# A change to a kernel

A Trainium2 kernel in Tile for eight cores. Each change is traced through the code before it is run; then its result is given, and at the end why.

## The inputs

From the reference program:

~~~python
kernel_name = 'mk_conv_preact_d2_conv_nchw32_ba6612'
_drawn_inputs = setup_float32
def setup_float32(seed: int = 0):
    np.random.seed(seed)
    _w = jnp.asarray
    def _rec_inputs():
        import jax
        import jax.numpy as jnp
        _gk = jax.random.key(0)
        x = -0.0001546 + 1 * jax.random.normal(jax.random.fold_in(_gk, 1), (8, 32, 512, 512), jnp.float32)
        return x
    x = _rec_inputs()
    def _L0_conv_setup():
        import jax, jax.numpy as jnp
        import numpy as np
        from jax import lax
        S_X = 0.05
        S_W = 0.01
        S_OUT = 0.1
        QMIN, QMAX = (-128.0, 127.0)
        N, C_IN, H, W = (16, 32, 512, 512)
        C_OUT, KH, KW = (32, 3, 3)
        def _quantize(v, scale):
            return jnp.clip(jnp.round(v / scale), QMIN, QMAX)
        key = jax.random.key(0)
        kx, kw, kb = jax.random.split(key, 3)
        x = jax.random.normal(kx, (N, C_IN, H, W), dtype=jnp.float32)
        weight = jax.random.normal(kw, (C_OUT, C_IN, KH, KW), dtype=jnp.float32) * 0.02
        bias = jax.random.normal(kb, (C_OUT,), dtype=jnp.float32) * 0.1
        return {'x': x, 'weight': weight, 'bias': bias}
    _L0_conv_all = _L0_conv_setup()
    _L0_conv_in = {k: v for k, v in _L0_conv_all.items() if k in ('weight', 'bias', )}
    del _L0_conv_all
    def _L1_conv_setup():
        import jax, jax.numpy as jnp
        import numpy as np
        K = 5
        def _adaptive_pool_matrix(size: int, k: int) -> jnp.ndarray:
            P = np.zeros((k, size), np.float32)
            for i in range(k):
                s = i * size // k
                e = -(-(i + 1) * size // k)
                P[i, s:e] = 1.0 / (e - s)
            return jnp.asarray(P)
        key = jax.random.key(0)
        k1, k2, k3 = jax.random.split(key, 3)
        B, Cin, Cout, H, W = (8, 32, 32, 256, 256)
        x = jax.random.normal(k1, (B, Cin, H, W), jnp.float32)
        conv_w = jax.random.normal(k2, (Cout, Cin), jnp.float32) * (1.0 / np.sqrt(Cin))
        conv_b = jax.random.normal(k3, (Cout,), jnp.float32) * 0.01
        return {'x': x, 'conv_w': conv_w, 'conv_b': conv_b}
    _L1_conv_all = _L1_conv_setup()
    _L1_conv_in = {k: v for k, v in _L1_conv_all.items() if k in ('conv_w', 'conv_b', )}
    del _L1_conv_all
    return {
        "x": x,
        "L0_conv_weight": _L0_conv_in["weight"],
        "L0_conv_bias": _L0_conv_in["bias"],
        "L1_conv_conv_w": _L1_conv_in["conv_w"],
        "L1_conv_conv_b": _L1_conv_in["conv_b"],
    }
def setup_float32(seed=0):
    import zlib
    import numpy as np
    out = dict(_drawn_inputs(seed))
    spreads = {}
    factors = {}
    for name, (base, spread) in spreads.items():
        noise = np.random.default_rng([zlib.crc32(name.encode()), seed]).standard_normal(out[name].shape)
        drawn = base * np.exp(spread * noise) if base else spread * noise
        out[name] = jnp.asarray(drawn.astype(out[name].dtype))
    for name, factor in factors.items():
        out[name] = (out[name] * factor).astype(out[name].dtype)
    return out
def setup_inputs():
    return {k: jnp.asarray(v).astype(jnp.bfloat16) for k, v in setup_float32(0).items()}
~~~

## The kernel

This version passes the check below.

~~~python
import contextlib
import numpy as np
import ml_dtypes
import concourse.bass as bass
from concourse import mybir
from concourse.libnrt import PhysicalAddress, get_dma_mask_from_physical
A = mybir.AluOpType
AF = mybir.ActivationFunctionType
BF = mybir.dt.bfloat16
F32 = mybir.dt.float32
F16 = mybir.dt.float16
POOL = mybir.EngineType.Pool
SP = mybir.EngineType.SP
PE = mybir.EngineType.PE
ACT = mybir.EngineType.Activation
DVE = mybir.EngineType.DVE
AX = mybir.AxisListType.X
NS = 8
NR = 8
W = 512
RPC = 64
NJ = 17
OFS = 1536.0
XB = 4
RING = 12
NLAND = 3
LAG = 0
OB = 6
def input_shard_spec():
    return {}
def _win(k):
    return k * 512 // 5, -(-(k + 1) * 512 // 5)
def _rank_windows(rank):
    ws = [k for k in range(5) if _win(k)[0] < (rank + 1) * RPC and _win(k)[1] > rank * RPC]
    assert 1 <= len(ws) <= 2
    return ws
OVS = [((b * 512 // 5) % RPC + 2) // 4 for b in range(1, 5)]
def _constants():
    p = np.arange(128)
    r, c = p // 32, p % 32
    h, R, c8 = p // 64, (p % 64) // 8, p % 8
    k = {}
    k["dl"] = (c[:, None] == c[None, :]).astype(np.float32)
    cs = (c[:, None] == np.arange(32)[None, :]).astype(np.float32)
    k["cs"] = np.stack([cs, cs * (r >= 2)[:, None], cs * (r < 2)[:, None]], 1).astype(ml_dtypes.bfloat16)
    k["dg"] = (c[:, None] // 2 == c[None, :] // 2).astype(np.float32)
    sel = np.zeros((32, 4, 128), np.float32)
    for g in range(4):
        sel[g * 8 + c8, g, p] = 1
    k["sel"] = sel
    rw = np.zeros((NR, 128, NJ, 64), np.float32)
    ov = np.zeros((NR, 128, 4, 32), np.float32)
    map2 = np.zeros((NR, 12, 27), np.float32)
    hw2 = 1.0 / (2 * 512 * 512)
    for rank in range(NR):
        ws = _rank_windows(rank)
        for j in range(NJ):
            for rr in range(4):
                row = 4 * j - 2 + rr
                if not 0 <= row < RPC:
                    continue
                g = rank * RPC + row
                for ch in range(32):
                    for gi, kw in enumerate(ws):
                        if _win(kw)[0] <= g < _win(kw)[1]:
                            rw[rank, rr * 32 + ch, j, gi * 32 + ch] = 1
                    if sum(_win(kw)[0] <= g < _win(kw)[1] for kw in ws) == 2:
                        ov[rank, rr * 32 + ch, OVS.index(j), ch] = 1
        for gi, kh in enumerate(ws):
            for kw in range(5):
                area = (_win(kh)[1] - _win(kh)[0]) * (_win(kw)[1] - _win(kw)[0])
                map2[rank, gi * 5 + kw, (4 - kh) * 5 + kw] = 1.0 / area
        map2[rank, 10, 25] = hw2
        map2[rank, 11, 26] = hw2
    k["rw"] = np.concatenate([rw.reshape(NR, 128, -1), ov.reshape(NR, 128, -1)], 2).astype(ml_dtypes.bfloat16)
    k["map2"] = map2.reshape(NR * 12, 27)
    map1 = np.zeros((NR, 2, 2), np.float32)
    map1[:, 0, 0] = hw2
    map1[:, 1, 1] = hw2
    map1 = map1.reshape(NR * 2, 2)
    k["map1"] = map1
    mk = np.ones((NR, 128, 8), np.float32)
    mk[0, :64, 1] = 0
    mk[7, 64:, 2] = 0
    mk[0, :, 3] = 0
    mk[7, :, 4] = 0
    mk[0, (R < 2) & (h == 0), 5] = 0
    mk[7, (R >= 6) & (h == 1), 6] = 0
    k["mk"] = mk
    slo = np.zeros((128, 32, 4), np.float32)
    shi = np.zeros((128, 32, 4), np.float32)
    for pp in range(128):
        if r[pp] >= 2:
            slo[pp, c[pp], r[pp] - 2] = 1
        else:
            shi[pp, c[pp], r[pp] + 2] = 1
    k["slh"] = np.stack([slo.reshape(128, 128), shi.reshape(128, 128)], 1).astype(ml_dtypes.bfloat16)
    m8 = np.zeros((128, 8, 4), np.float32)
    rm = np.zeros((128, 2, 128), np.float32)
    for pp in range(128):
        for ro in range(4):
            if 0 <= R[pp] - ro < 5:
                m8[pp, c8[pp], ro] = 1
        for u in range(2):
            rm[:, u, pp] = (r + 4 * u == R[pp])
    k["m8"] = m8.astype(ml_dtypes.bfloat16)
    k["rm"] = rm.astype(ml_dtypes.bfloat16)
    wm = np.zeros((128, 2, 5), np.float32)
    wm[r % 2 == 0, 0] = 1
    wm[r % 2 == 1, 1] = 1
    k["wm"] = wm
    return k
def kernel(tc, ins, outs):
    nc = tc.nc
    x, out = ins["x"], outs[0]
    V, S, T, G = nc.vector, nc.scalar, nc.tensor, nc.gpsimd
    pid = nc.sync.partition_id()
    pida = nc.scalar.partition_id()
    pidg = nc.gpsimd.partition_id()
    groups = [list(range(8))]
    kc = {n: nc.inline_tensor(np.ascontiguousarray(a), name="c_" + n) for n, a in _constants().items()}
    with (
        tc.sbuf_pool(name="const", bufs=1) as cp,
        tc.sbuf_pool(name="xp", bufs=XB) as xp_,
        tc.sbuf_pool(name="work", bufs=2) as wk,
        tc.sbuf_pool(name="small", bufs=2) as sm,
        tc.psum_pool(name="psc", bufs=4) as psc,
        tc.psum_pool(name="pso", bufs=1) as pso,
        tc.psum_pool(name="psw", bufs=1) as psw,
        tc.psum_pool(name="pss", bufs=1) as pss,
        contextlib.ExitStack() as late,
    ):
        setup = contextlib.ExitStack()
        tp = setup.enter_context(tc.sbuf_pool(name="setup", bufs=1))
        st = {}
        def base_of(eng):
            return {id(nc.sync): pid, id(nc.scalar): pida, id(nc.gpsimd): pidg}[id(eng)] * RPC
        def load_x(n, parts, engs, rows=range(4)):
            if n not in st:
                st[n] = dict(xt=xp_.tile([128, NJ + 2, W], BF, name="xt"))
            xt = st[n]["xt"]
            step = 16 // parts
            for a in range(0, 16, step):
                for r in rows:
                    eng = engs[r % len(engs)]
                    own = x[n, :, bass.ds(base_of(eng), RPC), :].rearrange("c (j r) w -> r c j w", r=4)
                    j0 = (1 if r >= 2 else 2) + a
                    eng.dma_start(out=xt[32 * r:32 * r + 32, j0:j0 + step, :], in_=own[(r + 2) % 4][:, a:a + step, :])
            if 3 not in rows:
                return
            eng = engs[-1]
            base = base_of(eng)
            htop = ((base + 508) & 511).with_bounds(min_val=0, max_val=508)
            hbot = ((base + 64) & 511).with_bounds(min_val=0, max_val=508)
            top = x[n, :, bass.ds(htop, 4), :].rearrange("c r w -> r c w")
            bot = x[n, :, bass.ds(hbot, 4), :].rearrange("c r w -> r c w")
            eng.dma_start(out=xt[64:128, 0, :], in_=top[0:2])
            eng.dma_start(out=xt[0:64, 1, :], in_=top[2:4])
            eng.dma_start(out=xt[64:128, NJ, :], in_=bot[0:2])
            eng.dma_start(out=xt[0:64, NJ + 1, :], in_=bot[2:4])
        warm = cp.tile([1, 1], F32, name="warm")
        V.memset(warm[:], 1.0)
        S.activation(warm[:], warm[:], AF.Sqrt)
        load_x(0, 2, [nc.scalar, nc.sync])
        load_x(1, 2, [nc.sync])
        def cload(name, shape, dt, src=None, pool=cp):
            t = pool.tile(shape, dt, name="k_" + name)
            nc.gpsimd.dma_start(out=t[:], in_=kc[name][:] if src is None else src)
            return t
        w0b = tp.tile([32, 32, 9], BF, name="w0b")
        nc.gpsimd.dma_start(out=w0b[:], in_=ins["L0_conv_weight"][:].rearrange("o i a b -> o i (a b)"))
        cs = cload("cs", [128, 3, 32], BF)
        dl = cload("dl", [128, 128], F32)
        w1b = tp.tile([32, 32], BF, name="w1b")
        nc.gpsimd.dma_start(out=w1b[:], in_=ins["L1_conv_conv_w"][:])
        b01 = tp.tile([32, 2], BF, name="b01")
        nc.gpsimd.dma_start(out=b01[:, 0:1], in_=ins["L0_conv_bias"][:].rearrange("(o a) -> o a", a=1))
        nc.gpsimd.dma_start(out=b01[:, 1:2], in_=ins["L1_conv_conv_b"][:].rearrange("(o a) -> o a", a=1))
        dg = cload("dg", [128, 128], F32)
        map1 = cload("map1", [16, 2], F32)
        sel = cload("sel", [32, 4, 128], F32, None, tp)
        rm = cload("rm", [128, 2, 128], BF, None, tp)
        mk = cload("mk", [128, 8], F32, kc["mk"][bass.ds(pidg, 1), :, :].rearrange("a p f -> (a p) f"))
        map2 = cload("map2", [96, 27], F32)
        m8 = cload("m8", [128, 8, 4], BF)
        wm = cload("wm", [128, 2, 5], F32)
        slh = cload("slh", [128, 2, 128], BF)
        rw = cload("rw", [128, NJ * 64 + 128], BF, kc["rw"][bass.ds(pidg, 1), :, :].rearrange("a p m -> (a p) m"))
        wlo = cp.tile([128, 3, 32], F16, name="wlo")
        whi = cp.tile([128, 3, 32], F16, name="whi")
        bias2 = cp.tile([128, 1], F32, name="bias2")
        wfb = cp.tile([128, 4, 4, 8], F32, name="wfb")
        wtab = cp.tile([32, 4, 128], BF, name="wtab")
        wtr = cp.tile([128, 2, 4, 128], BF, name="wtr")
        X2 = [cp.tile([128, 40], BF, name=f"X{i}") for i in range(2)]
        bv = cp.tile([128, 4], F32, name="bv")
        def setup_l0(between):
            wq = tp.tile([32, 288], F32, name="wq")
            MG = 12582912.0
            V.tensor_scalar(wq[:], w0b[:].rearrange("o i t -> o (i t)"), 100.0, MG, A.mult, A.add)
            V.tensor_scalar(wq[:], wq[:], MG, -128.0, A.subtract, A.max)
            V.tensor_scalar(wq[:], wq[:], 127.0, None, A.min)
            sb3 = tp.tile([32, 3], F32, name="sb3")
            V.tensor_reduce(sb3[:, 0:1], wq[:], AX, A.add)
            V.tensor_copy(sb3[:, 1:3], b01[:])
            wq4 = tp.tile([32, 9, 4, 32], F32, name="wq4")
            for r in range(4):
                V.tensor_copy(wq4[:, :, r, :], wq[:].rearrange("o (i t) -> o t i", t=9))
            between()
            psx = psc.tile([128, 512], F32, name="pC")
            for t in range(9):
                T.matmul(psx[:, t * 32:(t + 1) * 32], wq4[:, t, :, :].rearrange("o r i -> o (r i)"), dl[0:32, 0:32], start=True, stop=True)
            for kh in range(3):
                V.tensor_copy(wlo[32 * kh:32 * kh + 32, :, :], psx[32 * kh:32 * kh + 32, kh * 96:kh * 96 + 96].rearrange("p (k o) -> p k o", k=3))
                V.tensor_copy(whi[32 * kh + 32:32 * kh + 64, :, :], psx[32 * kh + 32:32 * kh + 64, kh * 96:kh * 96 + 96].rearrange("p (k o) -> p k o", k=3))
            psx = psc.tile([128, 512], F32, name="pC")
            T.matmul(psx[:, 0:2], dl[0:32, :], sb3[:, 0:2], start=True, stop=True)
            btmp = tp.tile([128, 1], F32, name="btmp")
            V.tensor_scalar(btmp[:], psx[:, 0:1], -0.005 * OFS, OFS, A.mult, A.add)
            V.scalar_tensor_tensor(bias2[:], psx[:, 1:2], 10.0, btmp[:], A.mult, A.add)
            return sb3
        w1f4 = tp.tile([32, 4, 32], F32, name="w1f4")
        def setup_l1a():
            for r in range(4):
                V.tensor_copy(w1f4[:, r, :], w1b[:])
            psx = psc.tile([128, 512], F32, name="pC")
            T.matmul(psx[:, 0:32], w1f4[:].rearrange("o r i -> o (r i)"), dl[0:32, 0:32], start=True, stop=True)
            psy = psc.tile([128, 512], F32, name="pC")
            T.matmul(psy[:], w1f4[:].rearrange("o r i -> o (r i)"), sel[:].rearrange("o a p -> o (a p)"), start=True, stop=True)
            V.memset(wfb[:], 0.0)
            for t in X2:
                V.memset(t[:], 0.0)
            return psx, psy
        def setup_l1b(sb3, psx, psy):
            for r in range(4):
                V.tensor_copy(wfb[32 * r:32 * r + 32, :, r, :], psx[32 * r:32 * r + 32, 0:32].rearrange("p (g c) -> p g c", g=4))
            V.tensor_copy(wtab[:].rearrange("i a p -> i (a p)"), psy[0:32, :])
            for u in range(2):
                V.tensor_tensor(wtr[:, u, :, :], psy[:].rearrange("i (a p) -> i a p", a=4), rm[:, u, :].unsqueeze(1).to_broadcast([128, 4, 128]), A.mult)
            ps = pss.tile([128, 512], F32, name="pS")
            for g in range(4):
                T.matmul(ps[:, g:g + 1], sel[:, g, :], sb3[:, 2:3], start=True, stop=True)
            V.tensor_copy(bv[:], ps[:, 0:4])
        V.memset(wlo[:], 0.0)
        V.memset(whi[:], 0.0)
        Lt = cp.tile([128, RING, 516], F16, name="Lt")
        Qt = cp.tile([128, RING, 516], F16, name="Qt")
        for t in (Lt, Qt):
            G.memset(t[:, :, 0:1], OFS)
            G.memset(t[:, :, 513:514], OFS)
        NF = 8
        Ft = [cp.tile([128, 516], BF, name=f"F{i}") for i in range(NF)]
        for t in Ft:
            G.memset(t[:, 0:2], 0.0)
            G.memset(t[:, 514:516], 0.0)
        sxw = cp.tile([128, 12], F32, name="sxw")
        sxt = cp.tile([128, 12], F32, name="sxt")
        G.memset(sxw[:], 0.0)
        G.memset(sxt[:], 0.0)
        sqs = cp.tile([128, 6], F32, name="sqs")
        junk = cp.tile([128, 4, W], BF, name="junk")
        CH = [(1, 3), (3, 7), (7, 11), (11, 15), (15, 16)]
        SG = [0, 5, 9, 13, 17, 19]
        VB = 5
        def square(xt, dst, c0, c):
            if c < 0:
                S.activation(junk[64:128, 0, :], xt[64:128, 1, :], AF.Square, accum_out=dst[64:128, c0:c0 + 1])
                S.activation(junk[0:64, 0, :], xt[0:64, NJ, :], AF.Square, accum_out=dst[0:64, c0:c0 + 1])
            else:
                a, b = CH[c]
                S.activation(junk[:, 0:b - a, :], xt[:, a + 1:b + 1, :], AF.Square, accum_out=dst[:, c0 + 1 + c:c0 + 2 + c])
        gate = cp.tile([128, 1], F32, name="gate")
        ev1 = cp.tile([16, 128], F32, name="ev1")
        ev2 = cp.tile([96, 128], F32, name="ev2")
        def gather(key, ev, pay):
            with tc.collective(replica_groups=groups, shared_outs=[ev[:]], sems=3, stream="ag" + key) as cc:
                inc = cc.remote_dma_broadcast_einops(ev[:], pay, remote_sem=cc.sems[0], repeat="R p f -> S (R p) f")
                cc.wait_inc(cc.sems[0], inc, acquire=[ev[:]])
        def new_s8(n):
            d = st[n]
            if "s8" not in d:
                d["s8"] = sm.tile([128, 12], F32, name="s8")
                V.memset(d["s8"][:, 0:6], 0.0)
        def total_half(n, k):
            xt = st[n]["xt"]
            new_s8(n)
            pT = psc.tile([128, 512], F32, name="pC")
            jobs = [(0, j + 1) for j in (range(1, 9) if k == 0 else range(9, 16))]
            total_mm(xt, pT, jobs if k == 0 else jobs + [(1, 1), (2, NJ)], True, True)
            V.tensor_reduce(st[n]["s8"][:, k:k + 1], pT[:], AX, A.add)
        def total_mm(xt, pT, jobs, first, last):
            for z, (u, j) in enumerate(jobs):
                T.matmul(pT[32 * (z % 4):32 * (z % 4) + 32, :], cs[:, u, :], xt[:, j, :],
                         start=first and z < 4, stop=last and z >= len(jobs) - 4, tile_position=(0, 32 * (z % 4)))
        def total_pe(n, c):
            d = st[n]
            xt = d["xt"]
            if "pT" not in d:
                d["pT"] = pso.tile([128, 512], F32, name=f"pO{n % 2}")
                new_s8(n)
            jobs = {1: [(0, j + 1) for j in range(1, 9)], 4: [(0, j + 1) for j in range(9, 16)] + [(1, 1), (2, NJ)]}
            if c in jobs:
                total_mm(xt, d["pT"], jobs[c] if c == 1 else jobs[4], c == 1, c == 4)
        def stats1_sq(n, c, dv=False):
            d = st[n]
            xt = d["xt"]
            if dv:
                a, b = CH[c]
                xs = xt[:, a + 1:b + 1, :]
                junkv = wk.tile([128, VB, W], BF, name="v")
                V.scalar_tensor_tensor(junkv[:, 0:b - a, :], xs, 1.0, xs, A.mult, A.mult, accum_out=d["s8"][:, 7 + c:8 + c])
            else:
                square(xt, d["s8"], 6, c)
        def stats1_send(n):
            d = st[n]
            s8 = d["s8"]
            if "pT" in d:
                V.tensor_reduce(s8[:, 0:1], d["pT"][:], AX, A.add)
            s2 = sm.tile([128, 2], F32, name="s2")
            V.tensor_reduce(s2[:], s8[:].rearrange("p (a b) -> p a b", a=2), AX, A.add)
            ps = pss.tile([128, 512], F32, name="pS")
            T.matmul(ps[0:2, 0:128], s2[:], dg[:], start=True, stop=True)
            pay = sm.tile([2, 128], F32, name="pay1")
            V.tensor_copy(pay[:], ps[0:2, 0:128])
            gather("1", ev1, pay[:])
        def stats1_var(n):
            ps = pss.tile([128, 512], F32, name="pS")
            T.matmul(ps[:, 0:2], ev1[:], map1[:], start=True, stop=True)
            q = st[n]["q"] = sm.tile([128, 16], F32, name="q1")
            variance(ps, 0, q, 1e-5)
        def stats1_recv(n):
            q = st[n]["q"]
            V.reciprocal(q[:, 1:2], q[:, 1:2])
            V.tensor_scalar(q[:, 2:3], q[:, 1:2], 20.0, None, A.mult)
            V.tensor_scalar(q[:, 3:4], q[:, 0:1], q[:, 2:3], None, A.mult)
            V.tensor_scalar(q[:, 4:9], mk[:, 0:5], q[:, 2:3], None, A.mult)
            V.tensor_scalar(q[:, 9:14], mk[:, 0:5], q[:, 3:4], OFS, A.mult, A.subtract)
        def root(q):
            S.activation(q[:, 1:2], q[:, 1:2], AF.Sqrt)
        def variance(ps, c, q, eps):
            V.tensor_copy(q[:, 0:2], ps[:, c:c + 2])
            V.scalar_tensor_tensor(q[:, 1:2], q[:, 0:1], q[:, 0:1], q[:, 1:2], A.mult, A.subtract)
            V.tensor_scalar(q[:, 1:2], q[:, 1:2], -1.0, eps, A.mult, A.add)
        def quant(n, c, move=False):
            d = st[n]
            xt, q = d["xt"], d["q"]
            a, b = SG[c], SG[c + 1]
            def clip(dst, s0, s1, o, p0, p1, q0, q1):
                while s0 < s1:
                    t = (s0 - o) % RING
                    e = min(s0 + 4, s1, s0 + RING - t)
                    V.tensor_scalar(dst[q0:q1, t:t + e - s0, 1:513], v[p0:p1, s0 - a:e - a, :], OFS - 128.0, OFS + 127.0, A.max, A.min)
                    s0 = e
            v = wk.tile([128, VB, W], F16, name="v")
            for s0, s1, k, p0, p1 in ((0, 1, 3, 64, 128), (1, 2, 1, 0, 128), (2, 17, 0, 0, 128), (17, 18, 2, 0, 128), (18, 19, 4, 0, 64)):
                lo, hi = max(s0, a), min(s1, b)
                if lo < hi:
                    V.tensor_scalar(v[p0:p1, lo - a:hi - a, :], xt[p0:p1, lo:hi, :], q[p0:p1, 4 + k:5 + k], q[p0:p1, 9 + k:10 + k], A.mult, A.subtract)
            clip(Lt, max(1, a), min(18, b), 1, 0, 128, 0, 128)
            if move:
                lo, hi = max(1, a), min(18, b)
                while lo < hi:
                    tl, th = (lo - 1) % RING, lo % RING
                    e = min(hi, lo + RING - tl, lo + RING - th)
                    nc.sync.dma_start(out=Qt[0:64, th:th + e - lo, 1:513], in_=Lt[64:128, tl:tl + e - lo, 1:513])
                    nc.sync.dma_start(out=Qt[64:128, tl:tl + e - lo, 1:513], in_=Lt[0:64, tl:tl + e - lo, 1:513])
                    lo = e
                if b > 18:
                    clip(Qt, 18, b, 1, 0, 64, 64, 128)
                return
            clip(Qt, a, min(18, b), 0, 64, 128, 0, 64)
            clip(Qt, max(1, a), b, 1, 0, 64, 64, 128)
        def blocks(c):
            return (SG[c] - 2 if c else 0), SG[c + 1] - 2
        def conv(n, j):
            d = st[n]
            c = [c for c in range(5) if blocks(c)[0] <= j < blocks(c)[1]][0]
            if ("v2", c) not in d:
                d["v2", c] = wk.tile([128, 4, W], F16, name="v2")
            ps = psc.tile([128, 512], F32, name="pC")
            for kx in range(3):
                f = dict(start=kx == 0, stop=kx == 2)
                T.matmul(ps[0:32, :], whi[:, kx, :], Qt[:, j % RING, kx:kx + 512], tile_position=(0, 0), **f)
                T.matmul(ps[32:64, :], wlo[:, kx, :], Lt[:, j % RING, kx:kx + 512], tile_position=(0, 32), **f)
                T.matmul(ps[64:96, :], whi[:, kx, :], Lt[:, j % RING, kx:kx + 512], tile_position=(0, 64), **f)
                T.matmul(ps[96:128, :], wlo[:, kx, :], Qt[:, (j + 1) % RING, kx:kx + 512], tile_position=(0, 96), **f)
            S.activation(d["v2", c][:, j - blocks(c)[0], :], ps[:], AF.Identity, bias=bias2[:], scale=0.005)
        def addx(n, c):
            d = st[n]
            xt = d["xt"]
            j0, j1 = blocks(c)
            vv = d["v2", c][:, 0:j1 - j0, :]
            V.tensor_scalar(vv, vv, OFS - 128.0, OFS + 127.0, A.max, A.min)
            V.tensor_scalar(vv, vv, OFS, 0.1, A.subtract, A.mult)
            xs = xt[:, j0 + 1:j1 + 1, :]
            V.tensor_tensor(xs, xs, vv, A.add)
            if j0 == 0:
                V.tensor_scalar(xt[:, 1, :], xt[:, 1, :], mk[:, 1:2], None, A.mult)
            if j1 == NJ:
                V.tensor_scalar(xt[:, NJ, :], xt[:, NJ, :], mk[:, 2:3], None, A.mult)
        def stats2_part(n, c):
            d = st[n]
            xt = d["xt"]
            if c == 0:
                d["pW"] = psw.tile([128, 512], F32, name="pW")
            for j in range(*blocks(c)):
                o = 64 * (j % 2)
                T.matmul(d["pW"][o:o + 64, :], rw[:, 64 * j:64 * j + 64], xt[:, j + 1, :], start=j < 2, stop=j >= NJ - 2, tile_position=(0, o))
            square(xt, sqs, 0, c)
            if c == 4:
                square(xt, sqs, 0, -1)
        def stats2_sum(n):
            d = st[n]
            psW, xt = d["pW"], d["xt"]
            pv = psc.tile([128, 512], F32, name="pC")
            for k, j in enumerate(OVS):
                T.matmul(pv[32 * k:32 * k + 32, :], rw[:, NJ * 64 + 32 * k:NJ * 64 + 32 * k + 32], xt[:, j + 1, :], start=True, stop=True, tile_position=(0, 32 * k))
            tw = sm.tile([128, 5], F32, name="tw")
            def wv(off, n_, ln):
                a = psW[:, off:off + ln]
                return bass.AP(a.tensor, a.offset, [list(a.ap[0]), [102, n_], [1, ln]])
            V.tensor_reduce(tw[:, 0:2], wv(0, 2, 103), AX, A.add)
            V.tensor_reduce(tw[:, 2:3], wv(204, 1, 104), AX, A.add)
            V.tensor_reduce(tw[:, 3:5], wv(307, 2, 103), AX, A.add)
            tot = sm.tile([128, 2], F32, name="tot")
            V.tensor_reduce(tot[:, 0:1], psW[:], AX, A.add)
            V.tensor_reduce(tot[:, 1:2], pv[:], AX, A.add)
            V.tensor_tensor(sxt[:, 10:11], tot[:, 0:1], tot[:, 1:2], A.subtract)
            for gi in range(2):
                V.tensor_tensor(sxw[:, 5 * gi:5 * gi + 5], tw[:], wm[:, gi, :], A.mult)
            V.tensor_reduce(sxt[:, 11:12], sqs[:], AX, A.add)
        def stats2_send(n):
            ps = pss.tile([128, 512], F32, name="pS")
            T.matmul(ps[0:12, 0:128], sxw[:], dl[:], start=True, stop=False)
            T.matmul(ps[0:12, 0:128], sxt[:], dg[:], start=False, stop=True)
            pay = sm.tile([12, 128], F32, name="pay2")
            V.tensor_copy(pay[:], ps[0:12, 0:128])
            gather("2", ev2, pay[:])
        def stats2_var(n):
            d = st[n]
            ps = d["ps2"] = pss.tile([128, 512], F32, name="pS")
            T.matmul(ps[:, 0:27], ev2[:], map2[:], start=True, stop=True)
            q = d["q2"] = sm.tile([128, 4], F32, name="q2")
            variance(ps, 25, q, 1e-5)
        def stats2_recv(n):
            d = st[n]
            ps, q = d["ps2"], d["q2"]
            V.reciprocal(q[:, 1:2], q[:, 1:2])
            X = X2[n % 2]
            xb = sm.tile([32, 1], F32, name="xb")
            xb2 = sm.tile([32, 2], BF, name="xb2")
            for r in range(4):
                b0, b1 = 32 * r, 32 * r + 32
                V.tensor_scalar(X[b0:b1, 5 * r:5 * r + 25], ps[b0:b1, 0:25], q[b0:b1, 0:1], q[b0:b1, 1:2], A.subtract, A.mult)
            V.tensor_scalar(xb[:], q[0:32, 0:1], q[0:32, 1:2], -1.0, A.mult, A.mult)
            V.tensor_copy(xb2[:, 0:1], xb[:])
            V.tensor_tensor(xb2[:, 1:2], xb[:], xb2[:, 0:1], A.subtract)
            wf = sm.tile([128, 128], BF, name="wf")
            V.tensor_scalar(wf[:], wfb[:].rearrange("p g r c -> p (g r c)"), q[:, 1:2], None, A.mult)
            d["X"], d["xb"], d["wf"] = X, xb2, wf
        def stats2_filters(n):
            d = st[n]
            X, xb = d["X"], d["xb"]
            ps = pss.tile([128, 512], F32, name="pS")
            for g in range(4):
                for k in range(2):
                    T.matmul(ps[:, 128 + g:129 + g], wtab[:, g, :], xb[:, k:k + 1], start=k == 0, stop=k == 1)
            for g in range(4):
                T.matmul(ps[:, g * 32:g * 32 + 20], wtr[:, 0, g, :], X[:, 20:40], start=True, stop=False)
                T.matmul(ps[:, g * 32:g * 32 + 20], wtr[:, 1, g, :], X[:, 0:20], start=False, stop=True)
            tt = sm.tile([128, 4, 20], BF, name="tt")
            fb = sm.tile([128, 4, 3], F32, name="fb")
            V.tensor_tensor(fb[:, :, 1], ps[:, 128:132], bv[:], A.add)
            V.tensor_scalar(fb[:, :, 0], fb[:, :, 1], mk[:, 5:6], None, A.mult)
            V.tensor_scalar(fb[:, :, 2], fb[:, :, 1], mk[:, 6:7], None, A.mult)
            V.tensor_tensor(tt[:], ps[:, 0:128].rearrange("p (g f) -> p g f", g=4)[:, :, 0:20], bv[:].unsqueeze(2).to_broadcast([128, 4, 20]), A.add)
            wd = sm.tile([128, 4, 5, 32], BF, name="wd")
            for g in range(4):
                V.tensor_tensor(
                    wd[:, g, :, :].rearrange("p x (c r) -> p x c r", c=8),
                    m8[:].unsqueeze(1).to_broadcast([128, 5, 8, 4]),
                    tt[:, g, :].rearrange("p (r x) -> p x r", r=4).unsqueeze(2).to_broadcast([128, 5, 8, 4]),
                    A.mult)
            d.update(fb=fb, wd=wd)
        fcnt = [0]
        def conv1(n, i, mid):
            d = st[n]
            xt, wf, fb, wd = d["xt"], d["wf"], d["fb"], d["wd"]
            kv = 0 if i == 0 else 2 if i == 7 else 1
            F = []
            po = []
            def residual(t):
                for g in range(4):
                    for h in range(2):
                        u = t ^ h
                        k0 = 64 * (1 - u)
                        T.matmul(po[h][32 * g:32 * g + 32, :], slh[k0:k0 + 64, u, 32 * g:32 * g + 32], xt[k0:k0 + 64, i + 8 * h + 1 + u, :],
                                 start=t == 0, stop=t == 1, tile_position=(k0, 32 * g))
            for g in range(4):
                if g == 2:
                    po += [pso.tile([128, 512], F32, name=f"pO{h}") for h in range(2)]
                    residual(0)
                ps = psc.tile([128, 512], F32, name="pC")
                for h in range(2):
                    for u in range(2):
                        pp = 64 * h + 32 * u
                        T.matmul(ps[pp:pp + 32, :], wf[:, 32 * g:32 * g + 32], xt[:, i + 8 * h + 1 + u, :], start=True, stop=True, tile_position=(0, pp))
                f = Ft[fcnt[0] % NF]
                fcnt[0] += 1
                S.activation(f[:, 2:514], ps[:], AF.Identity, bias=fb[:, g, kv:kv + 1], scale=1.0)
                F.append(f)
                if g in mid:
                    mid[g]()
            for dx in range(5):
                for g in (2, 3, 0, 1):
                    for h in range(2):
                        T.matmul(po[h][32 * g:32 * g + 32, :], wd[64 * h:64 * h + 64, g, dx, :], F[g][64 * h:64 * h + 64, dx:dx + 512],
                                 start=False, stop=False, tile_position=(64 * h, 32 * g))
            residual(1)
            return po
        def finish_pair(n, i, po):
            o = op_.tile([128, 2, W], BF, name="o")
            for h in range(2):
                V.tensor_copy(o[:, h, :], po[h][:])
            pend.append((n, i, o))
        scnt = [0]
        def send():
            n, i, o = pend.pop(0)
            land = lp.tile([128, 7, 2, W], BF, name="land")
            stream = f"out{scnt[0] % NLAND}"
            scnt[0] += 1
            k = scnt[0]
            with tc.collective(replica_groups=groups, shared_outs=[land[:]], sems=2, stream=stream, alternate_barrier_sems=True) as cc:
                for arm in tc.SwitchCoreId([POOL], n=128):
                    rk = arm.logical % 8
                    here = int(arm) % 128
                    chip = here // 8 * 8
                    if rk == 0:
                        cc.wait_entry_barrier(synchronizes=[land[:]])
                        cc.wait_inc(cc.sems[1], 16 * (NR - 1), acquire=[land[:]])
                    else:
                        [dst] = [chip + j for j in range(8)
                                 if PhysicalAddress.from_phys(chip + j, node_id=arm.node_id_4).to_logical() == arm.logical - rk]
                        pa = PhysicalAddress.from_phys(dst, node_id=arm.node_id_4)
                        mask = get_dma_mask_from_physical(here, dst)
                        parts = 16 // bin(mask).count("1")
                        for a in range(0, 2, 2 // parts):
                            e = a + 2 // parts
                            cc.remote_dma(land[:, rk - 1, a:e, :], o[:, a:e, :], remote_sem=cc.sems[1], pid=pa.pnc, routing_id=pa.rid,
                                          dma_engine_mask=mask, local_sem=cc.sems[0])
                        cc.wait_inc(cc.sems[0], 16, acquire_for_writing=[o[:]], block_collective=k > 8 * NS - 8)
            with tc.If(pid == 0):
                for h in range(2):
                    r0 = 4 * i + 32 * h
                    nc.sync.dma_start(out=out[n, :, r0:r0 + 4, :].rearrange("c r w -> c (r w)"), in_=o[:, h, :])
                dv = out[n].rearrange("c (m i r) w -> i r c m w", i=8, r=4)
                for r in range(4):
                    nc.sync.dma_start(out=dv[i, r, :, 2:2 * NR, :], in_=land[r::4, :, :, :].rearrange("c k b w -> c (k b) w"))
        pend = []
        with tc.manual_schedule(engines={PE, ACT, DVE, POOL, SP}):
            def first():
                for c in range(5):
                    total_pe(0, c)
                for c in (1, 2, 4, -1):
                    stats1_sq(0, c)
                for c in (0, 3):
                    stats1_sq(0, c, True)
                stats1_send(0)
            sb3 = setup_l0(first)
            psxy = setup_l1a()
            new_s8(1)
            for c in (0, 1, 2, 3, 4, -1):
                stats1_sq(1, c)
            stats1_var(0)
            root(st[0]["q"])
            stats1_recv(0)
            nc.sync.dma_start(out=gate[:], in_=st[0]["q"][:, 0:1])
            load_x(2, 1, [nc.sync])
            quant(0, 0)
            quant(0, 1)
            setup_l1b(sb3, *psxy)
            setup.close()
            lp = late.enter_context(tc.sbuf_pool(name="land", bufs=NLAND))
            op_ = late.enter_context(tc.sbuf_pool(name="ob", bufs=OB))
            for c in range(5):
                for j in range(*blocks(c)):
                    conv(0, j)
                if c + 2 < 5:
                    quant(0, c + 2, True)
                addx(0, c)
                if c:
                    stats2_part(0, c - 1)
                if c == 0:
                    for k in range(5):
                        total_pe(1, k)
                    stats1_send(1)
                if c == 3:
                    stats1_var(1)
                if c == 4:
                    root(st[1]["q"])
            load_x(3, 1, [nc.sync])
            stats2_part(0, 4)
            stats2_sum(0)
            stats1_recv(1)
            stats2_send(0)
            new_s8(2)
            quant(1, 0)
            for c in (-1, 0, 1):
                stats1_sq(2, c)
            total_half(2, 0)
            for j in range(3):
                conv(1, j)
            quant(1, 1)
            stats2_var(0)
            root(st[0]["q2"])
            stats2_recv(0)
            stats2_filters(0)
            for j in range(3, 5):
                conv(1, j)
            addx(1, 0)
            total_half(2, 1)
            quant(1, 2)
            for n in range(NS):
                m, p, e = n + 1, n + 2, n + 3
                A0, C0, D0 = m < NS, p < NS, e < NS
                KM = {0: [5, 6], 1: [7, 8, 9], 2: [10, 11, 12, 13], 3: [14, 15, 16]}
                KP = {6: [0, 1], 7: [2, 3, 4]}
                QM = {1: 3, 2: 4}
                AM = {2: [1], 3: [2], 4: [4]}
                for i in range(8):
                    after = [(m, 0)] if A0 and i == 0 else []
                    if A0:
                        for c in AM.get(i, []):
                            addx(m, c)
                            after.append((m, c))
                        if i in QM:
                            quant(m, QM[i])
                    if C0:
                        if i == 6:
                            quant(p, 1)
                    ks = [(m, k) for k in KM.get(i, [])] if A0 else []
                    ks += [(p, k) for k in KP.get(i, [])] if C0 else []
                    def mid1(i=i, ks=ks):
                        for k in ks[:1] if len(ks) > 1 else []:
                            conv(*k)
                        if A0 and i == 5:
                            stats2_send(m)
                        if C0 and i == 5:
                            quant(p, 0)
                        if C0 and i == 4:
                            stats1_var(p)
                    def mid3(i=i, ks=ks):
                        for k in ks[1:] or ks:
                            conv(*k)
                        if D0 and i in (5, 6):
                            total_half(e, i - 5)
                        if C0 and i == 4:
                            root(st[p]["q"])
                        if A0 and i == 6:
                            stats2_var(m)
                        if A0 and i == 7:
                            stats2_filters(m)
                        if C0 and i == 2:
                            stats1_send(p)
                    po = conv1(n, i, {1: mid1, 3: mid3})
                    if A0 and i == 3:
                        late3 = [(m, 3)]
                    elif A0 and i == 4:
                        after = late3 + after
                    for a in after:
                        stats2_part(*a)
                    if A0 and i == 3:
                        addx(m, 3)
                    finish_pair(n, i, po)
                    if C0 and i == 7:
                        addx(p, 0)
                    if A0 and i == 4:
                        stats2_sum(m)
                    if C0 and i == 4:
                        stats1_recv(p)
                    if D0 and i in (5, 6, 7):
                        new_s8(e)
                        for c in {5: [-1, 0], 6: [1], 7: [2]}[i]:
                            stats1_sq(e, c)
                    if A0 and i == 6:
                        root(st[m]["q2"])
                        stats2_recv(m)
                    if D0 and n and i < 2:
                        load_x(e, 1, [nc.sync], [2 * i, 2 * i + 1])
                    if C0:
                        if i in (0, 1):
                            stats1_sq(p, 3 + i, i == 0)
                        if n == 0 and i == 0:
                            stats1_sq(p, 2)
                    while len(pend) > LAG:
                        send()
                if C0:
                    quant(p, 2)
            while pend:
                send()
~~~

## The check

Each version is built for the chip and then run in the instruction-level simulator with its race detector on. The run must end, and the outputs must be finite and agree with the reference within bounds. A version can fail by a data race, a semaphore race, a deadlock, NaN or inf, wrong values, a read of memory that it has not written, or a refusal by the build. The simulator fills memory that was never written with NaN and refuses most reads of bytes that still belong to an earlier tile. Tile gives a tile its slot at its first write; tiles of one tag take their slots in the order in which the code first writes them, while other ready work may be reordered; a deadlock over slots is found when the kernel is built.

## Change 1, to the kernel above

~~~diff
--- before.py
+++ after.py
@@ -23,9 +23,10 @@
 OFS = 1536.0
 XB = 4
 RING = 12
-NLAND = 3
+NLAND = 4
 LAG = 0
-OB = 6
+OB = 3
+TAIL = 7
 def input_shard_spec():
     return {}
 def _win(k):
@@ -248,7 +249,7 @@
         for t in (Lt, Qt):
             G.memset(t[:, :, 0:1], OFS)
             G.memset(t[:, :, 513:514], OFS)
-        NF = 8
+        NF = 7
         Ft = [cp.tile([128, 516], BF, name=f"F{i}") for i in range(NF)]
         for t in Ft:
             G.memset(t[:, 0:2], 0.0)
@@ -518,10 +519,16 @@
                                  start=False, stop=False, tile_position=(64 * h, 32 * g))
             residual(1)
             return po
+        def own_rows(n, i, o):
+            for h in range(2):
+                r0 = 4 * i + 32 * h
+                nc.sync.dma_start(out=out[n, :, r0:r0 + 4, :].rearrange("c r w -> c (r w)"), in_=o[:, h, :])
         def finish_pair(n, i, po):
             o = op_.tile([128, 2, W], BF, name="o")
             for h in range(2):
                 V.tensor_copy(o[:, h, :], po[h][:])
+            if n < TAIL:
+                own_rows(n, i, o)
             pend.append((n, i, o))
         scnt = [0]
         def send():
@@ -550,12 +557,13 @@
                                           dma_engine_mask=mask, local_sem=cc.sems[0])
                         cc.wait_inc(cc.sems[0], 16, acquire_for_writing=[o[:]], block_collective=k > 8 * NS - 8)
             with tc.If(pid == 0):
-                for h in range(2):
-                    r0 = 4 * i + 32 * h
-                    nc.sync.dma_start(out=out[n, :, r0:r0 + 4, :].rearrange("c r w -> c (r w)"), in_=o[:, h, :])
+                if n >= TAIL:
+                    own_rows(n, i, o)
                 dv = out[n].rearrange("c (m i r) w -> i r c m w", i=8, r=4)
                 for r in range(4):
-                    nc.sync.dma_start(out=dv[i, r, :, 2:2 * NR, :], in_=land[r::4, :, :, :].rearrange("c k b w -> c (k b) w"))
+                    lv = land[r::4, :, :, :].rearrange("c k b w -> c (k b) w")
+                    for a, e in ((0, 14),) if n >= TAIL else ((0, 7), (7, 14)):
+                        nc.sync.dma_start(out=dv[i, r, :, 2 + a:2 + e, :], in_=lv[:, a:e, :])
         pend = []
         with tc.manual_schedule(engines={PE, ACT, DVE, POOL, SP}):
             def first():
~~~

### Trace

1. The hunks, in order.
 - Constants: `NLAND` 3 to 4 (tag `land`, streams `out0` to `out3`), `OB` 6 to 3 (tag `o`), new `TAIL = 7`.
 - `NF` 8 to 7: the fixed tiles `F0` to `F6`, and `fcnt[0] % NF`.
 - New `own_rows`: two SP DMAs from `o` to `out`. `finish_pair` calls it for `n < 7`, outside any `If`.
 - `send`: inside `tc.If(pid == 0)`, `own_rows` runs only for `n >= 7`; each `land` store becomes two of 7 row groups for `n < 7` and stays one of 14 otherwise.

2. Does SBUF still fit? The Trainium skill's SBUF page puts usable space at about 208 KiB per partition.
 - `const`: `warm` 4, `cs` 192, `dl` and `dg` 1024, `map1` 8, `mk` 32, `map2` 108, `m8` 64, `wm` 40, `slh` 512, `rw` 2432, `wlo`+`whi` 384, `bias2` 4, `wfb` 512, `wtab` 1024, `wtr` 2048, `X2` 160, `bv` 16. That is 8564.
 - `Lt`+`Qt` are 2·12·516·2 = 24768; seven `F` are 7224; `sxw`, `sxt`, `sqs` 120; `junk` 4096; `gate`, `ev1`, `ev2` 1028. `const` totals 45800.
 - `xp`: 19·512·2 = 19456, times 4 = 77824. `work`: 2·(5120+4096) = 18432. `small`: 2·2940 = 5880.
 - `land`: 7·2·512·2 = 14336, times 4 = 57344. `ob`: 3·2048 = 6144.
 - Sum: 45800+77824+18432+5880+57344+6144 = 211424. Rounding each tile to 32 B adds 408 in `const` (of which 168 for the `F` tiles) and 328 in `small`, giving 212160. That leaves 832 B. An eighth `F` (1056 rounded) would not have fitted, so the cut in `NF` is what pays for the fourth `land`. The `setup` pool is closed before `land` and `ob` open and is smaller than their 63488 B. The sum fits, narrowly.

3. Does a ring of seven `F` tiles overwrite one still being read? Pair 0 writes F0 to F3; pair 1 writes F4, F5, F6, F0; pair 2 writes F1 to F4; pair 63 starts at 252 % 7 = 0 and writes F0 to F3. In pair 1 the ACT write of F0 at g=3 must follow the 5·2 matmuls of pair 0 that read `F[0]`. `Ft` tiles are ordinary tracked tiles, so that WAR edge is generated. Could it close a cycle? Those matmuls stand earlier in PE order than pair 1's g=3 matmuls, and they wait only on pair 0's activations, earlier on ACT. The edge points backward in program order. Within one pair four consecutive indices modulo 7 are distinct. Columns 0:2 and 514:516 are zeroed for every one of the seven, and the activation touches only `f[:, 2:514]`.

4. Three `o` slots. With `LAG = 0`, each `finish_pair` is followed by `while len(pend) > LAG: send()`, so at most one entry is pending. Pair 0 takes slot 0, pair 1 slot 1, pair 2 slot 2; pair 3 writes slot 0 again and needs the reads of pair 0's `o` finished: the two `own_rows` DMAs and the remote DMA. The latter is covered by `cc.wait_inc(cc.sems[0], 16, acquire_for_writing=[o[:]], ...)`; the former are ordinary DMA reads that Tile tracks. At pair 63 the slot is 0, last used by pair 60. All the releasers were issued before the new `tensor_copy`, so nothing later in program order is needed to free a slot.

5. Does the new pairing of slot and stream confuse the local semaphore? Formerly an `o` slot recurred after 6 sends while its stream recurred after 3, so further sends on the same stream fell in between. Now the slot recurs after 3 and the stream after 4. The wait for send k belongs before the DVE write at k+3; send k+4, the next on that stream, reads an `o` that DVE writes after that. The wait thus comes ahead of the next send on that stream. `block_collective=k > 8 * NS - 8` covers sends 57 to 64, more than the last three `o` and the last four streams.

6. `land` and its streams. `scnt[0] % NLAND` gives out0, out1, out2, out3, out0; the tag has four slots first written in the same order and freed by SP stores issued in the same order, so slot and stream stay paired: send 1 and send 5 share both. Send 64 uses out3. `tc.collective` with `shared_outs=[land[:]]` still stands between the old stores out of a slot and new remote writes. The arrival count `16 * (NR - 1)` = 112 is per send and does not depend on `NLAND`. One more stream asks for a few more semaphores; the allocator's own count is not printed.

7. `own_rows` outside the `If`: seven other cores now also write `out[n, :, 4i+32h ...]`, the rows belonging to rank 0. Does that corrupt the result? If `out` were one memory for all cores, this would be eight unordered writers. The printed design speaks against it: each core's rows are sent into core 0's `land` so that core 0 stores all 16 row groups, which would serve no purpose if every core could reach that tensor. The cores with `pid != 0` previously left `out` entirely unwritten, so a comparison of their copies could not have passed. `outs[0]` being private per core is inferred from that; its allocation is not printed. Under it, the extra stores touch unchecked bytes.

8. On core 0, is `o` complete when stored? `own_rows` follows both `tensor_copy` calls, so each DMA carries a RAW dependency on DVE. For n=7 the call stays in the `If`, reached through the popped `o`. So each pair has its own rows stored exactly once: `n < TAIL` and `n >= TAIL` are complementary. `own_rows` is defined before both callers and takes `n, i, o` as arguments.

9. The split store. `lv` is [32, 14, 512]. For n < 7 the slices 0:7 and 7:14 go to m = 2:9 and 9:16; for n = 7, 0:14 goes to 2:16. Image row is 32m+4i+r, so index 2(k)+b maps to m = 2+2k+b, rank k+1 half b, as before. The halves are disjoint, and own rows have m = 0, 1, so no two DRAM writes coincide. Splitting at 7 cuts rank 4's two halves (k=3) apart, which is legal since `(k b)` is one uniform dimension of step 512. Partition stepping `r::4` is unchanged.

10. SP order. On every core SP now waits for DVE's copy before later `load_x` or stores. For n=1, i=0 the order is `own_rows`, then `load_x(4, ...)`, then the `If`. `own_rows` waits on DVE work earlier in the program, and that DVE work needs only loads issued earlier. No edge points forward, so no cycle appears; the cost is only time.

11. Forecast. The tightest place is space, closed by the sum 212160 against about 208 KiB. The riskiest new access is the unconditional write to `out` by seven other cores, closed by the gather under `tc.If(pid == 0)`, which only makes sense with a private `out`. Slot reuse, the `F` ring, the stream pairing and the row indices all close. The version should pass; the residual doubt is the narrow space margin and the unprinted allocation of `outs[0]`.

Verdict before the run: it passes the check (chance of passing: 83 in 100).

### Result

The version passed the check.

## Why change 1 passed

A near version was refused by the build:

~~~text
ValueError: Not enough space for pool "ob" with 8 kb per partition, max_allocated=0 in MemoryType.SB. There was 5.625 kb per partition left
Pool allocated at kernel.py:584
~~~

From that version to this one:

~~~diff
--- before.py
+++ after.py
@@ -26,5 +26,6 @@
 NLAND = 4
 LAG = 0
-OB = 4
+OB = 3
+TAIL = 7
 def input_shard_spec():
     return {}
@@ -249,5 +250,5 @@
             G.memset(t[:, :, 0:1], OFS)
             G.memset(t[:, :, 513:514], OFS)
-        NF = 8
+        NF = 7
         Ft = [cp.tile([128, 516], BF, name=f"F{i}") for i in range(NF)]
         for t in Ft:
@@ -519,8 +520,14 @@
             residual(1)
             return po
+        def own_rows(n, i, o):
+            for h in range(2):
+                r0 = 4 * i + 32 * h
+                nc.sync.dma_start(out=out[n, :, r0:r0 + 4, :].rearrange("c r w -> c (r w)"), in_=o[:, h, :])
         def finish_pair(n, i, po):
             o = op_.tile([128, 2, W], BF, name="o")
             for h in range(2):
                 V.tensor_copy(o[:, h, :], po[h][:])
+            if n < TAIL:
+                own_rows(n, i, o)
             pend.append((n, i, o))
         scnt = [0]
@@ -551,10 +558,11 @@
                         cc.wait_inc(cc.sems[0], 16, acquire_for_writing=[o[:]], block_collective=k > 8 * NS - 8)
             with tc.If(pid == 0):
-                for h in range(2):
-                    r0 = 4 * i + 32 * h
-                    nc.sync.dma_start(out=out[n, :, r0:r0 + 4, :].rearrange("c r w -> c (r w)"), in_=o[:, h, :])
+                if n >= TAIL:
+                    own_rows(n, i, o)
                 dv = out[n].rearrange("c (m i r) w -> i r c m w", i=8, r=4)
                 for r in range(4):
-                    nc.sync.dma_start(out=dv[i, r, :, 2:2 * NR, :], in_=land[r::4, :, :, :].rearrange("c k b w -> c (k b) w"))
+                    lv = land[r::4, :, :, :].rearrange("c k b w -> c (k b) w")
+                    for a, e in ((0, 14),) if n >= TAIL else ((0, 7), (7, 14)):
+                        nc.sync.dma_start(out=dv[i, r, :, 2 + a:2 + e, :], in_=lv[:, a:e, :])
         pend = []
         with tc.manual_schedule(engines={PE, ACT, DVE, POOL, SP}):
~~~

The change could most easily have broken on SBUF space. Moving `NLAND` from 3 to 4 adds one 14336 B `land` tile per partition.

The near version already had `NLAND = 4`, with `OB = 4` and `NF = 8`. Its message says that pool `ob` wanted 8 kb (8192 B) and that 5.625 kb (5760 B) was left.

`OB = 3` alone would not close that gap. Three `o` tiles of 2·512·2 = 2048 B need 6144 B, which is 384 B too many. `NF = 7` drops one 516-element bf16 tile of 1032 B, or 1056 B at 32 B rounding. About 6816 B is then free, which leaves about 672 B. The two lines are needed together. The deciding rule comes from the message: a pool must fit in what the earlier pools leave.

The smaller rings stay correct. Pair 1 reuses F0 after pair 0's matmuls, which are earlier in PE order. An `o` slot recurs after three sends. `acquire_for_writing=[o[:]]` makes later writes of `o` wait for the announced count. `own_rows` follows both `V.tensor_copy` calls, and Tile tracks its reads.

On a chip. No chip run of this version is shown, and a pass in the simulator leaves that open.

The trace in hindsight. The forecast was right. Step 2 decided it.

Step 2, "That leaves 832 B": the message gives 5760 B before `ob` with eight F tiles. Adding 1056 and subtracting 6144 leaves 672 B. The trace's total implies 5920 B there, which is 160 B too many. The same step says that "the cut in `NF` is what pays for the fourth `land`", which credits one line alone: with `OB = 4` the pool's 8192 B would still exceed 6816 B, so the cut in `OB` pays too.

Step 3, "they wait only on pair 0's activations": those matmuls also read `wd`, written by DVE.

Step 10, "needs only loads issued earlier": the copied `po` also depends on `wf`, hence on the peers' data in `ev2`. Those gathers are earlier in program order too, so no cycle follows.

Step 7 inferred a private `outs[0]`, and step 6 left the semaphore count open. The pass settles both as far as the check looks.

To carry over. When a change adds a slot to one pool and pays by shrinking others, total SBUF in bytes with tile rounding, and check whether each cut is needed on its own. Then walk the first reuse of every shortened ring.
